# Prologue reorder: key/receptance projections ahead of the gate/up pair, with PSUM banks, ring rows and attention stages rearranged to match

A Trainium2 kernel in raw Bass for eight cores, reviewed for correctness before it was run.

## The reference

~~~python
import numpy as np
import jax
import jax.numpy as jnp
def _softmax(x, axis=-1):
    return jax.nn.softmax(x, axis=axis)
def _gelu(x):
    return jax.nn.gelu(x, approximate=True)
def _silu(x):
    return jax.nn.silu(x)
def _sigmoid(x):
    return jax.nn.sigmoid(x)
def _layernorm(x, axis=-1, eps=1e-5):
    m = jnp.mean(x, axis=axis, keepdims=True)
    v = jnp.var(x, axis=axis, keepdims=True)
    return (x - m) / jnp.sqrt(v + eps)
def _scatter_add(tgt, idx, src, axis=0):
    return tgt.at[idx].add(src)
def _segment_sum(src, seg, n):
    return jax.ops.segment_sum(src, seg, n)
kernel_name = 'mk_prb_d1_jaxref_1024_92bada'
def setup_inputs(seed: int = 0):
    np.random.seed(seed)
    _w = jnp.asarray
    def _L0_attn_setup():
        import jax, jax.numpy as jnp
        import numpy as np
        import math
        NEG_INF = -1e+38
        def wkv_scan(w, u, k, v):
            B, T, C = k.shape
            def step(carry, kv_t):
                a, b, pp = carry
                kt, vt = kv_t
                ww = u + kt
                q = jnp.maximum(pp, ww)
                e1 = jnp.exp(pp - q)
                e2 = jnp.exp(ww - q)
                y = (e1 * a + e2 * vt) / (e1 * b + e2)
                ww2 = pp + w
                q2 = jnp.maximum(ww2, kt)
                e1b = jnp.exp(ww2 - q2)
                e2b = jnp.exp(kt - q2)
                return ((e1b * a + e2b * vt, e1b * b + e2b, q2), y)
            init = (jnp.zeros((B, C), k.dtype), jnp.zeros((B, C), k.dtype), jnp.full((B, C), NEG_INF, k.dtype))
            kT = jnp.swapaxes(k, 0, 1)
            vT = jnp.swapaxes(v, 0, 1)
            _, ys = jax.lax.scan(step, init, (kT, vT))
            return jnp.swapaxes(ys, 0, 1)
        key = jax.random.key(seed)
        B, T, C = (16, 1024, 1024)
        k1, k2, k3, k4 = jax.random.split(key, 4)
        x = jax.random.normal(k1, (B, T, C), dtype=jnp.float32)
        scale = 0.02
        Wk = jax.random.normal(k2, (C, C), dtype=jnp.float32) * scale
        Wr = jax.random.normal(k3, (C, C), dtype=jnp.float32) * scale
        Wo = jax.random.normal(k4, (C, C), dtype=jnp.float32) * scale
        h = np.arange(C, dtype=np.float64)
        decay_speed = -5.0 + 8.0 * (h / (C - 1)) ** (0.7 + 1.3 * 1)
        zigzag = ((np.arange(C) + 1) % 3 - 1) * 0.5
        time_first = np.ones(C) * math.log(0.3) + zigzag
        return {'x': x, 'Wk': Wk, 'Wr': Wr, 'Wo': Wo, 'time_decay': jnp.asarray(decay_speed, dtype=jnp.float32), 'time_first': jnp.asarray(time_first, dtype=jnp.float32)}
    _L0_attn_in = _L0_attn_setup()
    def _L0_ffn_setup():
        import jax, jax.numpy as jnp
        import numpy as np
        DIM = 1024
        HIDDEN = 3072
        SCALE = 1.0 / 127.0
        def _dequant(w_int, dtype):
            return w_int.astype(dtype) * jnp.asarray(SCALE, dtype)
        key = jax.random.key(seed)
        k_x, k_g, k_u, k_d = jax.random.split(key, 4)
        x = jax.random.normal(k_x, (4, 2048, DIM), dtype=jnp.float32)
        w_gate = jax.random.randint(k_g, (HIDDEN, DIM), -127, 128, dtype=jnp.int32)
        w_up = jax.random.randint(k_u, (HIDDEN, DIM), -127, 128, dtype=jnp.int32)
        w_down = jax.random.randint(k_d, (DIM, HIDDEN), -127, 128, dtype=jnp.int32)
        return {'x': x, 'w_gate': w_gate, 'w_up': w_up, 'w_down': w_down}
    _L0_ffn_in = _L0_ffn_setup()
    _d = {
        "L0_attn_x": _L0_attn_in["x"],
        "L0_attn_Wk": _L0_attn_in["Wk"],
        "L0_attn_Wr": _L0_attn_in["Wr"],
        "L0_attn_Wo": _L0_attn_in["Wo"],
        "L0_attn_time_decay": _L0_attn_in["time_decay"],
        "L0_attn_time_first": _L0_attn_in["time_first"],
        "L0_ffn_w_gate": _L0_ffn_in["w_gate"],
        "L0_ffn_w_up": _L0_ffn_in["w_up"],
        "L0_ffn_w_down": _L0_ffn_in["w_down"],
    }
    _x0 = _d["L0_attn_x"]
    _d["L0_attn_x"] = jax.random.normal(jax.random.fold_in(jax.random.key(seed), 1), (8, 4096, 1024), dtype=_x0.dtype)
    del _x0
    return _d
def reference(L0_attn_x, L0_attn_Wk, L0_attn_Wr, L0_attn_Wo, L0_attn_time_decay, L0_attn_time_first, L0_ffn_w_gate, L0_ffn_w_up, L0_ffn_w_down):
    def _L0_attn_ref(x, Wk, Wr, Wo, time_decay, time_first):
        import jax, jax.numpy as jnp
        import numpy as np
        import math
        NEG_INF = -1e+38
        def wkv_scan(w, u, k, v):
            B, T, C = k.shape
            def step(carry, kv_t):
                a, b, pp = carry
                kt, vt = kv_t
                ww = u + kt
                q = jnp.maximum(pp, ww)
                e1 = jnp.exp(pp - q)
                e2 = jnp.exp(ww - q)
                y = (e1 * a + e2 * vt) / (e1 * b + e2)
                ww2 = pp + w
                q2 = jnp.maximum(ww2, kt)
                e1b = jnp.exp(ww2 - q2)
                e2b = jnp.exp(kt - q2)
                return ((e1b * a + e2b * vt, e1b * b + e2b, q2), y)
            init = (jnp.zeros((B, C), k.dtype), jnp.zeros((B, C), k.dtype), jnp.full((B, C), NEG_INF, k.dtype))
            kT = jnp.swapaxes(k, 0, 1)
            vT = jnp.swapaxes(v, 0, 1)
            _, ys = jax.lax.scan(step, init, (kT, vT))
            return jnp.swapaxes(ys, 0, 1)
        k = jnp.einsum('btc,hc->bth', x, Wk)
        r = jnp.einsum('btc,hc->bth', x, Wr)
        v = r
        w = -jnp.exp(time_decay)
        y = wkv_scan(w, time_first, k, v)
        out = jax.nn.sigmoid(r) * y
        return jnp.einsum('bth,ch->btc', out, Wo)
    def _L0_ffn_ref(x, w_gate, w_up, w_down):
        import jax, jax.numpy as jnp
        import numpy as np
        DIM = 1024
        HIDDEN = 3072
        SCALE = 1.0 / 127.0
        def _dequant(w_int, dtype):
            return w_int.astype(dtype) * jnp.asarray(SCALE, dtype)
        wg = _dequant(w_gate, x.dtype)
        wu = _dequant(w_up, x.dtype)
        wd = _dequant(w_down, x.dtype)
        gate = jnp.einsum('bsd,hd->bsh', x, wg)
        up = jnp.einsum('bsd,hd->bsh', x, wu)
        h = jax.nn.silu(gate) * up
        return jnp.einsum('bsh,dh->bsd', h, wd)
    x = L0_attn_x
    xn = _layernorm(x, axis=-1)
    x = x + _L0_attn_ref(xn, L0_attn_Wk, L0_attn_Wr, L0_attn_Wo, L0_attn_time_decay, L0_attn_time_first) + _L0_ffn_ref(xn, L0_ffn_w_gate, L0_ffn_w_up, L0_ffn_w_down)
    return x
~~~

## The kernel before

This version passed the check below.

Parts that the change does not touch are left out, as marked.

~~~python
import numpy as np
import concourse.bass as bass
import concourse.mybir as mybir
from concourse.bass_utils import run_bass_kernel_spmd
from contextlib import ExitStack
F32 = mybir.dt.float32
BF16 = mybir.dt.bfloat16
F16 = mybir.dt.float16
I32 = mybir.dt.int32
Act = mybir.ActivationFunctionType
Alu = mybir.AluOpType
AX = mybir.AxisListType.X
NCORE = 8
T = 4096
C = 1024
HID = 3072
D = 128
TC = 512
NCH = T // TC
G = C // D
HG = HID // D
NT = TC // D
R = 4
NX = 4
NXR = 4
NM_INIT = 1.0e30
EPS = 1e-5
QP = HG // 2
Q0 = G - 1
PPQ = 14
CPQ = 6
GU = [(0, 0), (0, 1), (0, 2), (1, 0), (1, 1), (1, 2)]
for s0 in range(1, G):
    GU += [(0, 3 * s0 + 2), (1, 3 * s0 + 2)]
NG = len(GU)
KR = [(c0, g0) for c0 in range(NCH) for g0 in range(G)]
def quad_at(p, k):
    return k if p == 0 else Q0 + QP * (p - 1) + k
def quads_done(p):
    return Q0 + QP * p
def quad_rows(p, k):
    return (3 * k + 3, 3 * k + 4) if p == 0 else (2 * k, 2 * k + 1)
SLOTS = [("tr", l0) for l0 in range(NT)] + [("gu", 0), ("gu", 1), ("gu", 2), ("kr", 0)]
SLOTS += [("gu", 3), ("gu", 4), ("gu", 5)]
SLOT_AT = {u: q for q, u in enumerate(SLOTS)}
RING = [("gu", 0, 0), ("gu", 1, 0), ("gu", 2, 0), ("kr", 0, 0)]
RING_END = [4, 5, 6, 1]
RING_AT = {("gu", i0): GU[i0][1] for i0 in range(6)}
RING_AT[("kr", 0)] = 3
def ring_row(kind, row, c, uses, end):
    for u in uses:
        RING_AT[u] = len(RING)
    RING.append((kind, row, c))
    RING_END.append(end)
for s0 in range(1, G):
    for r0 in range(2):
        ring_row("q", quad_rows(0, s0 - 1)[r0], 0, [("q", s0 - 1, r0)], PPQ * s0)
    ring_row("gu", 3 * s0 + 2, 0, [("gu", 4 + 2 * s0), ("gu", 5 + 2 * s0)], 6 + 2 * s0)
    ring_row("kr", s0, 0, [("kr", s0)], s0 + 1)
NS = len(RING)
for c0 in range(1, NCH):
    for g0 in range(G):
        ring_row("kr", g0, c0, [("kr", G * c0 + g0)], G * c0 + g0 + 1)
    if c0 % 2 == 0:
        for h0 in range(HG):
            q0 = quad_at(c0 // 2, h0 // 2)
            ring_row("q", h0, c0, [("q", q0, h0 % 2)], PPQ * (q0 + 1))
NU = len(RING)
RING_SLOT = []
RING_TURN = []
RING_LAST = []
for n0, (kind0, row0, c0) in enumerate(RING):
    if n0 < NS:
        s0 = n0 % (R + 2)
    elif kind0 == "kr":
        s0 = (row0 + 2) % R if c0 == 1 else row0 % R
    else:
        s0 = row0 % (R + 2)
    seen0 = [n1 for n1 in range(n0) if RING_SLOT[n1] == s0]
    RING_SLOT.append(s0)
    RING_TURN.append(len([n1 for n1 in seen0 if n1 >= NS]) + 1)
    RING_LAST.append(seen0[-1] if seen0 else None)
def build_nc():
    nc = bass.Bass("TRN2", target_bir_lowering=False)
    x_hbm = nc.dram_tensor("x_tm", [T, C], F32, kind="ExternalInput").ap()
    gu_hbm = nc.dram_tensor("w_gu", [HG, D, 2048], I32, kind="ExternalInput").ap()
    kr_hbm = nc.dram_tensor("w_kr", [G, D, 2048], F32, kind="ExternalInput").ap()
    wd_hbm = nc.dram_tensor("w_dn", [D, 2, HG * 512], I32, kind="ExternalInput").ap()
    wo_hbm = nc.dram_tensor("w_o", [D, 2, G * 512], F32, kind="ExternalInput").ap()
    td_hbm = nc.dram_tensor("td_in", [D, G], F32, kind="ExternalInput").ap()
    tf_hbm = nc.dram_tensor("tf_in", [D, G], F32, kind="ExternalInput").ap()
    out_hbm = nc.dram_tensor("out_tm", [T, C], F32, kind="ExternalOutput").ap()
    es = ExitStack()
    with es:
        sem = {}
        names = ["io_td", "io_tf", "s_etd", "v_w", "s_ew", "g_id", "v_c",
                 "t_tr", "t_g", "t_u", "t_k", "t_r", "t_out", "t_p",
                 "s_sil", "s_rstd", "s_xt", "s_ev", "s_es", "s_ek", "s_rec", "s_cp", "s_sq",
                 "v_bn", "v_nb", "v_ev", "v_nm", "v_h", "v_zA", "v_den", "v_op", "v_add", "v_cc", "v_hq", "v_s", "v_t"]
        names += [f"ldc{i}" for i in range(R + 2)] + [f"ldb{i}" for i in range(R + 2)]
        names += [f"xl{i}" for i in range(NX)] + [f"xa{i}" for i in range(NX)]
        names += [f"xr{i}" for i in range(NXR)] + [f"st{i}" for i in range(NXR)]
        names += [f"wd{i}" for i in range(8)] + ["wo0", "wo1", "xd0", "xd1"]
        for name in names:
            sem[name] = es.enter_context(nc.semaphore(name))
        def sb(name, shape, dt):
            return es.enter_context(nc.sbuf_tensor(name, shape, dt)).ap()
# ... lines 108 to 137 left out
        SAB = work[:, 2048:2048 + 2 * (TC + 4)].rearrange("p (a t) -> p a t", a=2)
# ... lines 139 to 142 left out
                         for j in range(3)]
        sil21 = [w[:, 3072:3584] for w in wide]
        w_sum = [[w[:, 3584 + 512 * i:4096 + 512 * i].bitcast(F16).rearrange("p (m j) -> p m j", m=2)
                  for i in range(4)] for w in wide]
        pair = [[es.enter_context(nc.psum_tensor(f"ps{i}_{m}", [D, 512], F32)).ap() for m in range(2)]
                for i in range(3)]
        ps_o = [es.enter_context(nc.psum_tensor(f"ps_o{i}", [D, 512], F32)).ap() for i in range(2)]
        x_first = wd_bf[:, 1, 0:2 * NX * C].bitcast(F32)
        def bank(kind, idx, m):
            if kind == "tr" and idx >= NT:
                return ps_o[m]
            if kind == "gu" and idx >= 6:
                return pair[0][m] if idx % 2 else pair[2 - (idx // 2 - 2) % 2][m]
            if kind == "kr" and G <= idx < 2 * G:
                return pair[1 + idx % 2][m]
            if kind == "kr" and idx >= 2 * G:
                return pair[2 - idx % 2][m]
            if kind == "kr" and idx >= 1:
                return pair[2 - (idx - 1) % 2][m]
            return pair[SLOT_AT[(kind, idx)] % 3][m]
        def bank_x(k, m):
            return pair[2 - k % 2][m]
        bank_v = pair[0]
        bank_w = ps_o
        def row_w(n):
            slot = RING_SLOT[n]
            w = ring[slot] if slot < R else outp[1][:, (slot - R) * 2048:(slot - R + 1) * 2048]
            return w if RING[n][0] == "kr" else w.bitcast(F16)
        def row_parts(n):
            return row_w(n).rearrange("p (m k j) -> p m k j", m=2, k=2)
        def x_tile(l):
            return x_first[:, (l - NX) * C:(l - NX + 1) * C] if NX <= l < 2 * NX else x_buf[l % NX]
        def x_landed(l):
            if NX <= l < 2 * NX:
                return sem[f"xa{l - NX}"], 16
            return sem[f"xl{l % NX}"], 16 * max(1, l // NX)
        def loaded(n):
            if n < NS:
                return sem[f"ldc{n % (R + 2)}"], 16 * (n // (R + 2) + 1)
            return sem[f"ldb{RING_SLOT[n]}"], 16 * RING_TURN[n]
        def unit_done(n):
            return sem[{"gu": "t_u", "kr": "t_r", "q": "t_p"}[RING[n][0]]], RING_END[n]
        def flips_landed(eng, c):
            for i in range(2):
                eng.wait_ge(sem[f"xd{i}"], 32 * (c - 1))
        def out_rows(i):
            c, j = i // 8, i % 8
            t0 = c * TC + (j % NT) * D
            return t0, (j // NT) * 512
        with nc.Block() as blk:
            @blk.sync
            def _(sy):
                def x_load(l):
                    c = l // NT
                    if l >= 2 * NX:
                        sy.wait_ge(sem["s_xt"], l - NX + 1 if l >= 3 * NX else l - 2 * NX + 1)
                    if c >= 2 and c % 2 == 0 and l % NT == 0:
                        sy.wait_ge(sem["t_p"], PPQ * quads_done(c // 2 - 1))
# ... lines 201 to 208 left out
                def out_store(i):
                    t0, c0 = out_rows(i)
                    sy.wait_ge(sem["v_add"], i + 1)
                    sy.dma_start(out=out_hbm[t0:t0 + D, c0:c0 + 512],
                                 in_=xres[i % NXR]).then_inc(sem[f"st{i % NXR}"], 16)
                    if i + 3 < 8 * NCH:
                        res_load(i + 3)
                for l in range(NX):
# ... lines 217 to 222 left out
                for i in range(3):
                    res_load(i)
                for c in range(NCH):
                    if c >= 2 and c % 2 == 0:
                        out_store(8 * c - 1)
                    for g in range(G):
                        if g >= 1:
                            out_store(8 * c + g - 1)
                        elif c % 2 == 1:
                            out_store(8 * c - 1)
                        if c + 2 < NCH and c % 2 == 0:
                            if g == 0:
                                for t in range(NT):
                                    x_load(NT * (c + 2) + t)
                            if 2 <= g < 2 + NT:
                                x_load(NT * (c + 3) + g - 2)
                out_store(8 * NCH - 1)
                for i in range(NXR):
                    sy.wait_ge(sem[f"st{i}"], 16 * len(range(i, 8 * NCH, NXR)))
            @blk.gpsimd
            def _(gp):
# ... lines 244 to 258 left out
                for n in range(NU):
                    kind, row, c = RING[n]
                    if n == NS + R:
                        gp.wait_ge(sem["s_xt"], 2 * NX)
                        gp.wait_ge(sem["v_hq"], 4 * Q0)
                        for k in range(4):
                            wd_second(k)
# ... lines 266 to 268 left out
                    if RING_LAST[n] is not None:
                        gp.wait_ge(*unit_done(RING_LAST[n]))
                    gp.dma_start(out=row_w(n), in_=(kr_hbm if kind == "kr" else gu_hbm)[row]
                                 ).then_inc(loaded(n)[0], 16)
                    if 4 <= n < 4 + HG:
                        wd_block(n - 4)
                    if NS - 4 <= n < NS:
                        wo_block(n - NS + 4)
            @blk.tensor
            def _(te):
                def acquire(kind, idx):
                    if kind == "tr" and idx >= NT:
                        te.wait_ge(sem["s_ev"], idx)
                        te.wait_ge(sem["v_ev"], idx)
                        return
                    if kind == "gu" and idx >= 6:
                        if idx % 2:
                            te.wait_ge(sem["v_cc"], CPQ * (idx // 2 - 2))
                        else:
                            te.wait_ge(sem["v_h"], idx if idx == 6 else idx - 1)
                            te.wait_ge(sem["v_zA"], idx // 2 - 2)
                        return
                    if kind == "kr" and 1 <= idx < G:
                        te.wait_ge(sem["s_sq"], 4 * (idx - 1) + 3)
                        te.wait_ge(sem["v_hq"], 4 * (idx - 1) + 3)
                        return
                    if kind == "kr" and idx >= G:
                        c, g = KR[idx]
                        if c == 1 and g == 0:
                            te.wait_ge(sem["v_h"], NG - 1)
                        if c % 2 == 1 and (g == 1 or g == 0 and c >= 3):
                            te.wait_ge(sem["v_hq"], 4 * quads_done(c // 2) - (0 if g else 4))
                        te.wait_ge(sem["v_zA"], idx if idx == 2 * G else idx - 1)
                        return
                    q = SLOT_AT[(kind, idx)]
                    if q < 3:
                        return
                    pk, pi = SLOTS[q - 3]
                    if pk == "gu":
                        te.wait_ge(sem["v_h"], pi + 1)
                    elif pk == "kr":
                        te.wait_ge(sem["v_zA"], pi + 1)
                    else:
                        te.wait_ge(sem["s_ev"], pi + 1)
                        te.wait_ge(sem["v_ev"], pi + 1)
# ... lines 314 to 320 left out
                def xn_ready(c):
                    if c < 2:
                        te.wait_ge(sem["s_ev"], NT * (c + 1))
                        te.wait_ge(sem["v_ev"], NT * (c + 1))
                    else:
                        flips_landed(te, c)
                def proj(kind, idx, c, done_a, done_b, between=None):
                    acquire(kind, idx)
                    n = RING_AT[(kind, idx)]
# ... lines 330 to 345 left out
                                        skip_group_check=True)
                    ins.then_inc(sem["t_p"], 1)
                def quad(p, k):
                    qd = quad_at(p, k)
                    c = 2 * p
                    w = min(p, 1)
                    na, nb = RING_AT[("q", qd, 0)], RING_AT[("q", qd, 1)]
                    a, b = row_parts(na), row_parts(nb)
                    b11, b21, b22 = xn[0][:, 0:G // 2, :], xn[0][:, G // 2:G, :], xn[1][:, G // 2:G, :]
                    t1, t2, t3, t4 = [x_sum[:, i] for i in range(4)]
                    s1, s2, s4 = [w_sum[w][i] for i in (0, 1, 2 + qd % 2)]
                    xg, xu = bank_x(k, 0), bank_x(k, 1)
                    if p == 0:
                        te.wait_ge(sem["v_h"], 4 if k == 0 else 5 + 2 * k)
                    elif k == 0:
                        flips_landed(te, c + 1)
                        te.wait_ge(sem["v_zA"], G * (c + 1) - 1)
                    elif k == 1:
                        te.wait_ge(sem["v_zA"], G * (c + 1))
                    te.wait_ge(*loaded(na))
                    if qd >= 2:
                        te.wait_ge(sem["s_sq"], 4 * (qd - 2) + 3)
                    product(xg, a[:, 0, 0, :], b11, True, False)
                    if qd >= 2:
                        te.wait_ge(sem["v_hq"], 4 * (qd - 2) + 3)
                    product(xu, a[:, 1, 0, :], b11, True, False)
                    if k == 0:
                        te.wait_ge(sem["v_t"], 4 * p + 4)
                    te.wait_ge(sem["v_s"], 4 * qd + 1)
                    if p == 0:
                        te.wait_ge(sem["v_h"], 5 if k == 0 else 6 + 2 * k)
                    if qd >= 1:
                        te.wait_ge(sem["v_cc"], CPQ * (qd - 1) + 5)
                    product(bank_v[0], s1[:, 0, :], t1, True, False)
                    if qd >= 1:
                        te.wait_ge(sem["v_cc"], CPQ * qd)
                    product(bank_v[1], s1[:, 1, :], t1, True, False)
                    te.wait_ge(sem["v_s"], 4 * qd + 3)
                    te.wait_ge(sem["s_cp"], CPQ * qd + 1)
                    product(xg, s2[:, 0, :], t2, False, False)
                    te.wait_ge(sem["s_cp"], CPQ * qd + 2)
                    product(xu, s2[:, 1, :], t2, False, False)
                    if k == 0 and p >= 1:
                        te.wait_ge(sem["v_add"], 8 * c)
                    product(bank_w[0], a[:, 0, 1, :], b21, True, True)
                    te.wait_ge(sem["s_cp"], CPQ * qd + 3)
                    product(xg, b[:, 0, 0, :], t3, False, False)
                    te.wait_ge(sem["s_cp"], CPQ * qd + 4)
                    product(xu, b[:, 1, 0, :], t3, False, False)
                    product(bank_w[1], a[:, 1, 1, :], b21, True, True)
                    te.wait_ge(sem["s_cp"], CPQ * qd + 5)
                    product(xg, b[:, 0, 1, :], t4, False, True)
                    te.wait_ge(sem["v_s"], 4 * qd + 4)
                    te.wait_ge(sem["v_cc"], CPQ * qd + 2)
                    product(bank_v[0], s4[:, 0, :], b22, False, True)
                    te.wait_ge(sem["s_cp"], CPQ * qd + 6)
                    product(xu, b[:, 1, 1, :], t4, False, True)
                    te.wait_ge(sem["v_cc"], CPQ * qd + 3)
                    product(bank_v[1], s4[:, 1, :], b22, False, True)
                def h_ready(c, left):
                    if c < 2:
                        te.wait_ge(sem["v_h"], NG)
                    te.wait_ge(sem["v_hq"], 4 * quads_done(c // 2) - 4 * left)
                def out_unit(i):
                    c, j = i // 8, i % 8
# ... lines 411 to 415 left out
                    for hg in range(HG):
                        if c == 0 and tt == 0 and hg % 6 == 0:
                            te.wait_ge(sem[f"wd{4 * half + hg // 6}"], 16 if half else 96)
                        if j == 0 and hg == 0:
                            h_ready(c, 1)
# ... lines 421 to 424 left out
                    if c == 0 and tt == 0:
                        te.wait_ge(sem[f"wo{half}"], 16 if half else 64)
                    if j == 0:
                        te.wait_ge(sem["v_op"], G * (c + 1))
# ... lines 429 to 440 left out
                xn_ready(0)
                proj("gu", 0, 0, "t_g", "t_u")
                tr(4)
                proj("gu", 1, 0, "t_g", "t_u")
                tr(5)
                proj("gu", 2, 0, "t_g", "t_u")
                tr(6)
                proj("kr", 0, 0, "t_k", "t_r", between=7)
                xn_ready(1)
                for i in range(3, 6):
                    proj("gu", i, 1, "t_g", "t_u")
                for s in range(1, G):
                    quad(0, s - 1)
                    for i in range(4 + 2 * s, 6 + 2 * s):
                        proj("gu", i, GU[i][0], "t_g", "t_u")
                    proj("kr", s, 0, "t_k", "t_r")
                for c in range(NCH):
                    if c >= 2 and c % 2 == 0:
                        for k in range(QP):
                            quad(c // 2, k)
                    if 1 <= c < NCH - 1:
                        xn_ready(c + 1)
                    for g in range(G):
                        if c < NCH - 1:
                            proj("kr", G * (c + 1) + g, c + 1, "t_k", "t_r")
                        out_unit(8 * c + g)
            @blk.scalar
            def _(sc):
# ... lines 469 to 474 left out
                def ln_xt(l):
# ... lines 476 to 478 left out
                    if l >= 2 * NT + 2:
                        sc.wait_ge(sem[f"xd{l % 2}"], 16 * (l // 2 - NT))
                    elif l >= 2:
                        sc.wait_ge(sem["t_tr"], l - 1)
                    sc.wait_ge(sem["v_nb"], l + 1)
                    sc.activation(out=xt[l % 2], in_=x_tile(l), func=Act.Identity,
                                  bias=nbias[l % 2], scale=rstd[l % 2]).then_inc(sem["s_xt"], 1)
                def ln_flip(l):
                    c, t = l // NT, l % NT
                    sc.wait_ge(sem["s_xt"], l + 1)
                    if t == 0:
                        if c < 4:
                            sc.wait_ge(sem["t_u"], NG)
                        sc.wait_ge(sem["t_p"], PPQ * quads_done(c // 2 - 1))
                        sc.wait_ge(sem["t_r"], G * (c - 1))
                    sc.dma_start(out=xn[c % 2][:, :, t * D:(t + 1) * D], in_=xt[l % 2],
                                 transpose=True).then_inc(sem[f"xd{l % 2}"], 16)
                def ln_ev(l):
                    c, t = l // NT, l % NT
                    sc.wait_ge(sem["t_tr"], l + 1)
                    sc.copy(out=xn[c % 2][:, 0:4, t * D:(t + 1) * D],
                            in_=bank("tr", l, 0).rearrange("p (k t) -> p k t", t=D)).then_inc(sem["s_ev"], 1)
                def att_rec(a):
                    sc.wait_ge(sem["v_den"], a + 1)
                    sc.activation(out=den, in_=den, func=Act.Ln)
                    sc.drain()
                    sc.activation(out=den, in_=den, func=Act.Exp, scale=-1.0).then_inc(sem["s_rec"], 1)
                def att_exp(a):
                    c, g = KR[a]
                    if c >= 3 and c % 2 == 1 and g == 0:
                        sc.wait_ge(sem["v_hq"], 4 * quads_done(c // 2))
                    sc.wait_ge(sem["v_nm"], a + 1)
                    sc.activation(out=esb[:, g:g + 1], in_=nm[(c + 1) % 2][:, g:g + 1], func=Act.Exp,
                                  bias=nm[c % 2][:, g:g + 1], scale=-1.0).then_inc(sem["s_es"], 1)
                    sc.activation(out=ek, in_=bank("kr", a, 0), func=Act.Exp, bias=nm[c % 2][:, g:g + 1])
                    sc.wait_ge(sem["t_r"], a + 1)
                    sc.activation(out=enr, in_=bank("kr", a, 1), func=Act.Exp,
                                  scale=-1.0).then_inc(sem["s_ek"], 1)
                def gate(i):
                    if i >= 3:
                        sc.wait_ge(sem["v_h"], i - 2)
                    sc.wait_ge(sem["t_g"], i + 1)
                    sc.activation(out=silu[i % 3], in_=bank("gu", i, 0), func=Act.Silu,
                                  scale=1.0 / 127.0).then_inc(sem["s_sil"], 1)
                def quad(p, k):
# ... lines 524 to 527 left out
                        sc.copy(out=buf, in_=src).then_inc(sem["s_cp"], 1)
                    def silu_of(out, src):
                        sc.activation(out=out, in_=src, func=Act.Silu,
                                      scale=1.0 / 127.0).then_inc(sem["s_sq"], 1)
                    if qd >= 1:
                        sc.wait_ge(sem["v_hq"], 4 * (qd - 1) + 1)
                    copied(c1b[w][0], bank_x(k, 0), 1)
                    copied(c1b[w][1], bank_x(k, 1), 2)
                    if qd >= 1:
                        sc.wait_ge(sem["v_hq"], 4 * qd)
                    copied(u2b[w][0], bank_x(k, 0), 5)
                    copied(u2b[w][1], bank_x(k, 1), 6)
                    if p == 0 and k >= 1:
                        att_rec(k)
                    copied(u3b[w][0], bank_x(k, 0), 8)
                    copied(u3b[w][1], bank_x(k, 1), 9)
                    sc.wait_ge(sem["v_cc"], CPQ * qd + 1)
                    silu_of(c1b[w][0], c1b[w][0])
                    sc.wait_ge(sem["v_cc"], CPQ * qd + 2)
                    silu_of(u3b[w][0], u3b[w][0])
                    sc.wait_ge(sem["t_p"], PPQ * qd + 11)
                    silu_of(sil21[w], bank_x(k, 0))
                    sc.wait_ge(sem["v_cc"], CPQ * qd + 5)
                    silu_of(u2b[w][0], u2b[w][0])
                sc.wait_ge(sem["v_c"], 1)
                ln_rstd(0)
                ln_xt(0)
                ln_rstd(1)
                ln_xt(1)
# ... lines 557 to 576 left out
                ln_ev(4)
                ln_xt(6)
                gate(1)
                ln_ev(5)
                ln_rstd(7)
                ln_xt(7)
                ln_ev(6)
                gate(2)
                ln_ev(7)
                att_exp(0)
                for i in range(3, 6):
                    gate(i)
                att_rec(0)
                for s in range(1, G):
                    quad(0, s - 1)
                    for i in range(4 + 2 * s, 6 + 2 * s):
                        gate(i)
                    att_exp(s)
                att_rec(G - 1)
                for c in range(NCH):
                    if c >= 2 and c % 2 == 0:
                        sc.wait_ge(sem["v_op"], G * (c + 1))
                        for k in range(QP):
                            quad(c // 2, k)
                    late = 1 - c % 2
                    for g in range(G):
                        a = G * (c + 1) + g
                        l = NT * (c + 2) + g - late
                        here = c + 2 < NCH and 0 <= g - late < NT
                        if c < NCH - 1 and g >= 1:
                            att_rec(a - 1)
                        if here:
                            ln_rstd(l)
                        if c + 2 < NCH and 1 <= g - late <= NT:
                            ln_flip(l - 1)
                        if c < NCH - 1:
                            att_exp(a)
                        if here:
                            ln_xt(l)
                    if c < NCH - 1:
                        att_rec(G * (c + 2) - 1)
            @blk.vector
            def _(ve):
# ... lines 620 to 632 left out
                def ln_ev(l):
                    c, t = l // NT, l % NT
                    ve.wait_ge(sem["t_tr"], l + 1)
                    ve.tensor_copy(xn[c % 2][:, 4:8, t * D:(t + 1) * D],
                                   bank("tr", l, 1).rearrange("p (k t) -> p k t", t=D)).then_inc(sem["v_ev"], 1)
                def att_max(a):
                    c, g = KR[a]
                    ve.wait_ge(sem["t_k"], a + 1)
                    ve.reduce_max(kmax[:, g:g + 1], bank("kr", a, 0), axis=AX)
                    ve.drain()
                    ve.scalar_tensor_tensor(out=nm[c % 2][:, g:g + 1], in0=kmax[:, g:g + 1], scalar=-1.0,
                                            in1=nm[(c + 1) % 2][:, g:g + 1],
                                            op0=Alu.mult, op1=Alu.min).then_inc(sem["v_nm"], 1)
                def att_scan(a):
                    g = KR[a][1]
                    ve.wait_ge(sem["s_es"], a + 1)
                    ve.drain()
                    ve.tensor_scalar_mul(SAB[:, :, 0], stt[:, g, :], esb[:, g:g + 1])
                    ve.wait_ge(sem["s_ek"], a + 1)
                    ve.tensor_mul(zA, ek, bank("kr", a, 1)).then_inc(sem["v_zA"], 1)
                    ve.drain()
                    ve.tensor_tensor_scan(out=SAB[:, 0, 1:TC + 1], data0=ewv[:, g:g + 1].to_broadcast([D, TC]),
                                          data1=zA, initial=SAB[:, 0, 0:1], op0=Alu.mult, op1=Alu.add)
                    ve.tensor_tensor_scan(out=SAB[:, 1, 1:TC + 1], data0=ewv[:, g:g + 1].to_broadcast([D, TC]),
                                          data1=ek, initial=SAB[:, 1, 0:1], op0=Alu.mult, op1=Alu.add)
                def att_den(a):
                    g = KR[a][1]
                    ve.drain()
# ... lines 661 to 666 left out
                    ve.scalar_tensor_tensor(out=den, in0=enr, scalar=1.0, in1=den,
                                            op0=Alu.add, op1=Alu.mult).then_inc(sem["v_den"], 1)
                def att_out(a):
                    c, g = KR[a]
                    ve.wait_ge(sem["s_rec"], a + 1)
                    ve.tensor_mul(outp[c % 2][:, g * TC:(g + 1) * TC], zA, den).then_inc(sem["v_op"], 1)
                def ffn_h(i):
                    c, hg = GU[i]
                    ve.wait_ge(sem["s_sil"], i + 1)
                    ve.wait_ge(sem["t_u"], i + 1)
                    ve.scalar_tensor_tensor(out=h_act[c % 2][:, hg * TC:(hg + 1) * TC], in0=bank("gu", i, 1),
                                            scalar=1.0 / (127.0 * 127.0), in1=silu[i % 3],
                                            op0=Alu.mult, op1=Alu.mult).then_inc(sem["v_h"], 1)
                def x_sums(p, part):
                    lo, hi = slice(0, G // 2), slice(G // 2, G)
                    if part == 0:
                        ve.wait_ge(sem["s_xt"], NT * (2 * p + 2))
                        if p == 0:
                            ve.wait_ge(sem["s_ev"], 2 * NT)
                            ve.wait_ge(sem["v_ev"], 2 * NT)
                        else:
                            flips_landed(ve, 2 * p)
                            flips_landed(ve, 2 * p + 1)
                        ve.tensor_sub(x_sum[:, 0], xn[1][:, lo, :], xn[0][:, lo, :]).then_inc(sem["v_t"], 1)
                        ve.tensor_sub(x_sum[:, 2], xn[1][:, hi, :], xn[1][:, lo, :]).then_inc(sem["v_t"], 1)
                    else:
                        ve.wait_ge(sem["v_t"], 4 * p + 1)
                        ve.tensor_sub(x_sum[:, 1], xn[1][:, hi, :], x_sum[:, 0]).then_inc(sem["v_t"], 1)
                        ve.wait_ge(sem["v_t"], 4 * p + 3)
                        ve.tensor_sub(x_sum[:, 3], xn[0][:, hi, :], x_sum[:, 1]).then_inc(sem["v_t"], 1)
                def w_sums(p, k):
                    qd = quad_at(p, k)
                    na, nb = RING_AT[("q", qd, 0)], RING_AT[("q", qd, 1)]
# ... lines 700 to 713 left out
                def quad(p, k):
# ... lines 715 to 717 left out
                    def h_tile(row, ch):
                        return h_act[ch][:, rows[row] * TC:(rows[row] + 1) * TC]
                    def summed(buf, src):
                        ve.tensor_add(buf, buf, src).then_inc(sem["v_cc"], 1)
                    def h_out(row, ch, up, sil):
                        ve.scalar_tensor_tensor(out=h_tile(row, ch), in0=up, scalar=1.0 / (127.0 * 127.0),
                                                in1=sil, op0=Alu.mult, op1=Alu.mult).then_inc(sem["v_hq"], 1)
                    if p >= 1 and k + 1 < QP:
                        w_sums(p, k + 1)
                    ve.wait_ge(sem["t_p"], PPQ * qd + 7)
                    summed(c1b[w][0], bank_w[0])
                    ve.wait_ge(sem["s_cp"], CPQ * qd + 5)
                    summed(u3b[w][0], bank_v[0])
                    ve.wait_ge(sem["s_cp"], CPQ * qd + 6)
                    summed(u3b[w][1], bank_v[1])
                    ve.wait_ge(sem["t_p"], PPQ * qd + 10)
                    summed(c1b[w][1], bank_w[1])
                    if p == 0 and k >= 1:
                        att_out(k)
                    ve.wait_ge(sem["s_sq"], 4 * qd + 1)
                    ve.wait_ge(sem["v_cc"], CPQ * qd + 4)
                    h_out(0, 0, c1b[w][1], c1b[w][0])
                    ve.wait_ge(sem["t_p"], PPQ * qd + 12)
                    summed(u2b[w][0], bank_v[0])
                    ve.wait_ge(sem["s_sq"], 4 * qd + 2)
                    h_out(1, 1, u3b[w][1], u3b[w][0])
                    ve.wait_ge(sem["s_sq"], 4 * qd + 3)
                    ve.wait_ge(sem["t_p"], PPQ * qd + 13)
                    h_out(1, 0, bank_x(k, 1), sil21[w])
                    ve.wait_ge(sem["t_p"], PPQ * qd + 14)
                    summed(u2b[w][1], bank_v[1])
                    ve.wait_ge(sem["s_sq"], 4 * qd + 4)
                    ve.wait_ge(sem["v_cc"], CPQ * qd + 6)
                    h_out(0, 1, u2b[w][1], u2b[w][0])
# ... lines 752 to 779 left out
                ve.wait_ge(sem["s_ew"], 1)
                ffn_h(0)
                ln_ev(4)
                ln_bn(7)
                ffn_h(1)
                ln_ev(5)
                ln_nb(7)
                ln_ev(6)
                ffn_h(2)
                ln_ev(7)
                att_max(0)
                att_scan(0)
                ffn_h(3)
                x_sums(0, 0)
                ffn_h(4)
                x_sums(0, 1)
                w_sums(0, 0)
                ffn_h(5)
                att_den(0)
                att_out(0)
                for s in range(1, G):
                    if s >= 2:
                        att_scan(s - 1)
                        att_den(s - 1)
                    quad(0, s - 1)
                    ffn_h(4 + 2 * s)
                    if s + 1 < G:
                        w_sums(0, s)
                    ffn_h(5 + 2 * s)
                    att_max(s)
                att_scan(G - 1)
                att_den(G - 1)
                att_out(G - 1)
                for c in range(NCH):
                    if c >= 2 and c % 2 == 0:
                        for k in range(QP):
                            quad(c // 2, k)
                    late = 1 - c % 2
                    for g in range(G):
                        a = G * (c + 1) + g
                        l = NT * (c + 2) + g - late
                        here = c + 2 < NCH and 0 <= g - late < NT
                        if here:
                            ln_bn(l)
                        if c < NCH - 1:
                            att_max(a)
                        if g >= 1:
                            res_add(8 * c + g - 1)
                        if c < NCH - 1 and g >= 1:
                            att_out(a - 1)
                        if here:
                            ln_nb(l)
                        if c < NCH - 1:
                            att_scan(a)
                            att_den(a)
                        if c % 2 == 1 and c < NCH - 1 and g in (5, 6):
                            x_sums(c // 2 + 1, g - 5)
                        if c % 2 == 1 and c < NCH - 1 and g == 7:
                            w_sums(c // 2 + 1, 0)
                    if c < NCH - 1:
                        att_out(G * (c + 2) - 1)
                    res_add(8 * c + 7)
    return nc
def kernel(L0_attn_x, L0_attn_Wk, L0_attn_Wr, L0_attn_Wo,
           L0_attn_time_decay, L0_attn_time_first,
           L0_ffn_w_gate, L0_ffn_w_up, L0_ffn_w_down):
    x = np.asarray(L0_attn_x, dtype=np.float32)
    def cols(w, n):
        return np.asarray(w).reshape(n, D, G, D).transpose(0, 3, 2, 1)
    def rows(w, n):
        return np.asarray(w).reshape(2, 512, n, D).transpose(3, 0, 2, 1).reshape(D, 2, n * 512)
    w_kr = np.ascontiguousarray(np.stack([cols(L0_attn_Wk, G), cols(L0_attn_Wr, G)], axis=2)
                                .reshape(G, D, 2048).astype(np.float32))
# ... lines 853 to 867 left out
    out = np.stack([np.asarray(r["out_tm"]) for r in res.results])
    return out
~~~

## The change

In the prologue, each step runs a Strassen-like quad and then projections for chunks 0 and 1. The change issues the `kr` projection straight after the quad and before the two `gu` projections, so the attention chain of group s starts earlier and overlaps the FFN work. Ring order, PSUM bank parity, acquire waits and the scalar and vector programs follow the new order. Reciprocal and output of attention group 0 move into the next quad, and those of group 7 into the main loop. The single `v_t` wait is split so that products start as soon as their own operand sum exists.

~~~diff
--- before.py
+++ after.py
@@ -54,10 +54,10 @@
     RING_END.append(end)
 for s0 in range(1, G):
     for r0 in range(2):
         ring_row("q", quad_rows(0, s0 - 1)[r0], 0, [("q", s0 - 1, r0)], PPQ * s0)
+    ring_row("kr", s0, 0, [("kr", s0)], s0 + 1)
     ring_row("gu", 3 * s0 + 2, 0, [("gu", 4 + 2 * s0), ("gu", 5 + 2 * s0)], 6 + 2 * s0)
-    ring_row("kr", s0, 0, [("kr", s0)], s0 + 1)
 NS = len(RING)
 for c0 in range(1, NCH):
     for g0 in range(G):
         ring_row("kr", g0, c0, [("kr", G * c0 + g0)], G * c0 + g0 + 1)
@@ -151,15 +151,15 @@
         def bank(kind, idx, m):
             if kind == "tr" and idx >= NT:
                 return ps_o[m]
             if kind == "gu" and idx >= 6:
-                return pair[0][m] if idx % 2 else pair[2 - (idx // 2 - 2) % 2][m]
+                return pair[0][m] if idx % 2 else pair[2 - (idx // 2 - 3) % 2][m]
             if kind == "kr" and G <= idx < 2 * G:
                 return pair[1 + idx % 2][m]
             if kind == "kr" and idx >= 2 * G:
                 return pair[2 - idx % 2][m]
             if kind == "kr" and idx >= 1:
-                return pair[2 - (idx - 1) % 2][m]
+                return pair[2 - idx % 2][m]
             return pair[SLOT_AT[(kind, idx)] % 3][m]
         def bank_x(k, m):
             return pair[2 - k % 2][m]
         bank_v = pair[0]
@@ -284,14 +284,14 @@
                     if kind == "gu" and idx >= 6:
                         if idx % 2:
                             te.wait_ge(sem["v_cc"], CPQ * (idx // 2 - 2))
                         else:
-                            te.wait_ge(sem["v_h"], idx if idx == 6 else idx - 1)
-                            te.wait_ge(sem["v_zA"], idx // 2 - 2)
+                            te.wait_ge(sem["s_sq"], 4 * (idx // 2 - 3) + 3)
+                            te.wait_ge(sem["v_hq"], 4 * (idx // 2 - 3) + 3)
                         return
                     if kind == "kr" and 1 <= idx < G:
-                        te.wait_ge(sem["s_sq"], 4 * (idx - 1) + 3)
-                        te.wait_ge(sem["v_hq"], 4 * (idx - 1) + 3)
+                        te.wait_ge(sem["v_h"], 6 if idx == 1 else 2 * idx + 3)
+                        te.wait_ge(sem["v_zA"], 1)
                         return
                     if kind == "kr" and idx >= G:
                         c, g = KR[idx]
                         if c == 1 and g == 0:
@@ -354,10 +354,12 @@
                     b11, b21, b22 = xn[0][:, 0:G // 2, :], xn[0][:, G // 2:G, :], xn[1][:, G // 2:G, :]
                     t1, t2, t3, t4 = [x_sum[:, i] for i in range(4)]
                     s1, s2, s4 = [w_sum[w][i] for i in (0, 1, 2 + qd % 2)]
                     xg, xu = bank_x(k, 0), bank_x(k, 1)
-                    if p == 0:
-                        te.wait_ge(sem["v_h"], 4 if k == 0 else 5 + 2 * k)
+                    if p == 0 and k == 0:
+                        te.wait_ge(sem["v_h"], 4)
+                    elif p == 0:
+                        te.wait_ge(sem["v_zA"], k + 1)
                     elif k == 0:
                         flips_landed(te, c + 1)
                         te.wait_ge(sem["v_zA"], G * (c + 1) - 1)
                     elif k == 1:
@@ -369,9 +371,9 @@
                     if qd >= 2:
                         te.wait_ge(sem["v_hq"], 4 * (qd - 2) + 3)
                     product(xu, a[:, 1, 0, :], b11, True, False)
                     if k == 0:
-                        te.wait_ge(sem["v_t"], 4 * p + 4)
+                        te.wait_ge(sem["v_t"], 4 * p + 1)
                     te.wait_ge(sem["v_s"], 4 * qd + 1)
                     if p == 0:
                         te.wait_ge(sem["v_h"], 5 if k == 0 else 6 + 2 * k)
                     if qd >= 1:
@@ -379,8 +381,10 @@
                     product(bank_v[0], s1[:, 0, :], t1, True, False)
                     if qd >= 1:
                         te.wait_ge(sem["v_cc"], CPQ * qd)
                     product(bank_v[1], s1[:, 1, :], t1, True, False)
+                    if k == 0:
+                        te.wait_ge(sem["v_t"], 4 * p + 3)
                     te.wait_ge(sem["v_s"], 4 * qd + 3)
                     te.wait_ge(sem["s_cp"], CPQ * qd + 1)
                     product(xg, s2[:, 0, :], t2, False, False)
                     te.wait_ge(sem["s_cp"], CPQ * qd + 2)
@@ -392,8 +396,10 @@
                     product(xg, b[:, 0, 0, :], t3, False, False)
                     te.wait_ge(sem["s_cp"], CPQ * qd + 4)
                     product(xu, b[:, 1, 0, :], t3, False, False)
                     product(bank_w[1], a[:, 1, 1, :], b21, True, True)
+                    if k == 0:
+                        te.wait_ge(sem["v_t"], 4 * p + 4)
                     te.wait_ge(sem["s_cp"], CPQ * qd + 5)
                     product(xg, b[:, 0, 1, :], t4, False, True)
                     te.wait_ge(sem["v_s"], 4 * qd + 4)
                     te.wait_ge(sem["v_cc"], CPQ * qd + 2)
@@ -450,11 +456,11 @@
                 for i in range(3, 6):
                     proj("gu", i, 1, "t_g", "t_u")
                 for s in range(1, G):
                     quad(0, s - 1)
+                    proj("kr", s, 0, "t_k", "t_r")
                     for i in range(4 + 2 * s, 6 + 2 * s):
                         proj("gu", i, GU[i][0], "t_g", "t_u")
-                    proj("kr", s, 0, "t_k", "t_r")
                 for c in range(NCH):
                     if c >= 2 and c % 2 == 0:
                         for k in range(QP):
                             quad(c // 2, k)
@@ -536,12 +542,12 @@
                     if qd >= 1:
                         sc.wait_ge(sem["v_hq"], 4 * qd)
                     copied(u2b[w][0], bank_x(k, 0), 5)
                     copied(u2b[w][1], bank_x(k, 1), 6)
-                    if p == 0 and k >= 1:
-                        att_rec(k)
                     copied(u3b[w][0], bank_x(k, 0), 8)
                     copied(u3b[w][1], bank_x(k, 1), 9)
+                    if p == 0:
+                        att_rec(k)
                     sc.wait_ge(sem["v_cc"], CPQ * qd + 1)
                     silu_of(c1b[w][0], c1b[w][0])
                     sc.wait_ge(sem["v_cc"], CPQ * qd + 2)
                     silu_of(u3b[w][0], u3b[w][0])
@@ -585,15 +591,13 @@
                 ln_ev(7)
                 att_exp(0)
                 for i in range(3, 6):
                     gate(i)
-                att_rec(0)
                 for s in range(1, G):
                     quad(0, s - 1)
+                    att_exp(s)
                     for i in range(4 + 2 * s, 6 + 2 * s):
                         gate(i)
-                    att_exp(s)
-                att_rec(G - 1)
                 for c in range(NCH):
                     if c >= 2 and c % 2 == 0:
                         sc.wait_ge(sem["v_op"], G * (c + 1))
                         for k in range(QP):
@@ -602,9 +606,9 @@
                     for g in range(G):
                         a = G * (c + 1) + g
                         l = NT * (c + 2) + g - late
                         here = c + 2 < NCH and 0 <= g - late < NT
-                        if c < NCH - 1 and g >= 1:
+                        if c < NCH - 1 and (g >= 1 or c == 0):
                             att_rec(a - 1)
                         if here:
                             ln_rstd(l)
                         if c + 2 < NCH and 1 <= g - late <= NT:
@@ -731,9 +735,9 @@
                     ve.wait_ge(sem["s_cp"], CPQ * qd + 6)
                     summed(u3b[w][1], bank_v[1])
                     ve.wait_ge(sem["t_p"], PPQ * qd + 10)
                     summed(c1b[w][1], bank_w[1])
-                    if p == 0 and k >= 1:
+                    if p == 0:
                         att_out(k)
                     ve.wait_ge(sem["s_sq"], 4 * qd + 1)
                     ve.wait_ge(sem["v_cc"], CPQ * qd + 4)
                     h_out(0, 0, c1b[w][1], c1b[w][0])
@@ -790,27 +794,22 @@
                 att_max(0)
                 att_scan(0)
                 ffn_h(3)
                 x_sums(0, 0)
+                w_sums(0, 0)
                 ffn_h(4)
                 x_sums(0, 1)
-                w_sums(0, 0)
                 ffn_h(5)
                 att_den(0)
-                att_out(0)
                 for s in range(1, G):
-                    if s >= 2:
-                        att_scan(s - 1)
-                        att_den(s - 1)
                     quad(0, s - 1)
-                    ffn_h(4 + 2 * s)
                     if s + 1 < G:
                         w_sums(0, s)
+                    att_max(s)
+                    ffn_h(4 + 2 * s)
+                    att_scan(s)
                     ffn_h(5 + 2 * s)
-                    att_max(s)
-                att_scan(G - 1)
-                att_den(G - 1)
-                att_out(G - 1)
+                    att_den(s)
                 for c in range(NCH):
                     if c >= 2 and c % 2 == 0:
                         for k in range(QP):
                             quad(c // 2, k)
@@ -824,9 +823,9 @@
                         if c < NCH - 1:
                             att_max(a)
                         if g >= 1:
                             res_add(8 * c + g - 1)
-                        if c < NCH - 1 and g >= 1:
+                        if c < NCH - 1 and (g >= 1 or c == 0):
                             att_out(a - 1)
                         if here:
                             ln_nb(l)
                         if c < NCH - 1:
~~~

## The check

The check is the build for the chip, then a run in the instruction-level simulator with its race detector on. The run must end, and the outputs must be finite and agree with the reference within bounds. The ways it can end:

A. it passes
B. a data race: two accesses to the same memory (SBUF, PSUM or DRAM) that nothing orders, a PSUM bank conflict among them
C. a semaphore race: a wait that different increments can meet, or an increment or clear that is not ordered with a wait and can change what the wait sees
D. deadlock or hang: instructions wait on each other for ever, whether the build finds the cycle, the simulator stops, or the run times out
E. NaN or inf turns up in an output or on the way
F. wrong values: finite, but they differ from the reference by more than the check allows
G. a read of memory that was never written or still holds another tile's data, or an access out of bounds
H. the build refuses the kernel: no space, an operand or instruction that the hardware rules do not allow, or a check of the builder such as low-precision accumulation
I. the chip stops the program with an error

## The review, before the run

**PSUM banks inside the prologue (s = 1..7).** New map: quad k=s-1 uses `pair[2-(s-1)%2]`, `pair[0]` and `ps_o`. `kr(s)` uses `pair[2-s%2]`, even `gu(4+2s)` uses the quad's own pair, and odd `gu` uses `pair[0]`.
- `kr(1)` takes pair[1] after gu5; it waits `v_h` 6. Safe.
- `kr(s)`, s≥2, follows gu(2s+2) in the same pair; it waits `v_h` 2s+3. Safe.
- Even gu follows bank_x(s-1); `s_sq` and `v_hq` at 4(s-1)+3 cover sil21 and the third h_out, the last readers. Safe.
- Odd gu waits for all six `v_cc` of the quad. Safe.
- Quad k≥1 follows `kr(k)`; it waits `v_zA` k+1, which also carries the scalar reads through `s_ek`. Safe.

**Handover from prologue to main loop.** This place deserves the least trust. Neither the `kr` bank rule for G ≤ idx < 2G (`pair[1 + idx % 2]`) nor its acquire is edited.
- `kr(8)` writes pair[1].
- Before the change, pair[1] was last held by gu18: (9-2)%2 = 1. `te.wait_ge(sem["v_h"], NG - 1)`, that is 19, was exactly ffn_h(18). `kr(7)` sat in pair[2].
- After the change the two swap. gu18 is in pair[2-(9-3)%2] = pair[2], and `kr(7)` is in pair[2-7%2] = pair[1].
- `kr(8)` therefore needs zA(7), which is `v_zA` ≥ 8. The acquire asks for `idx - 1` = 7, which zA(6) already satisfies.

The remaining question is whether `v_h` ≥ 19 implies zA(7). The vector order at s=7 is quad(0,6), att_max(7), ffn_h(18), att_scan(7), ffn_h(19), att_den(7). The nineteenth `v_h` fires before att_scan(7).

In att_scan(7), `ve.tensor_mul(zA, ek, bank("kr", a, 1))` reads pair[1][1]. The second half of `kr(8)` writes that bank.

Other paths do not close the gap:
- The acquires of gu18 and gu19 wait only on quad 6.
- `loaded(32)` depends on ring row 26, `kr(6)`, through `t_r` ≥ 7.
- The PE's later waits on `v_op` and `v_h` NG come in out_unit(0), after `kr(8)`.
- The scalar reads of pair[1] are covered: att_exp(7) precedes gate(18), which feeds ffn_h(18). Only the vector read is open.

gu19 and the first half of `kr(8)` likely delay the write long enough for right numbers, but nothing orders the pair. `kr(9)` on pair[2] after gu18 is safe.

**Ring.** Rows, slots and consumption all follow q, q, kr, gu. Row n waits for row n-6, already consumed in PE order. The tail slots (row 26 kr6, 27 gu, 30 kr7, 31 gu) carry the matching `RING_END`. Rows 4 and 5 use fresh slots, so the earlier `w_sums(0, 0)` cannot block on a slot. It also stays behind `x_sums(0, 0)` and its `s_xt` 8 wait.

**x_sum.** `v_t` order is t1, t3, t2, t4. Waits 4p+1, 4p+3 and 4p+4 match t1, t2/t3 and t4.

**Attention buffers.** att_out(s-1) is inside quad(0,s-1), before att_scan(s) overwrites zA and att_den(s) overwrites den. att_exp(s) waits `v_nm` s+1, issued after att_den(s-1), so ek and enr are free. att_rec and att_out run once for each index; index 7 is handled by `g >= 1 or c == 0`.

**Deadlock.** att_rec(k) needs att_den(k), which precedes the vector's quad(0,k). att_exp(s) needs att_max(s), then `kr(s)`, all after quad s-1. out_unit(0) needs att_out(7), which needs only `kr(8)` done and att_rec(7). No cycle found.

**Numerics and shapes.** The arithmetic is unchanged; only order and banks move.

Chances: A 9%, B 82%, C 2%, D 3%, E 0.5%, F 2%, G 1%, H 0.5%, I 0%.

Forecast: B

## The result

The version failed with a data race.

~~~text
PsumBankConflict: PSUM bank conflict (core 0): PE WRITE(ps1_1) and the earlier DVE READ(ps1_1) both use PSUM bank 3, partitions 0-31, and nothing orders them: the earlier instruction is DVE instruction #247 and engine PE is only synchronized with DVE instructions through #245. Two engines may not access one 2048-byte PSUM bank within the same 32-partition quadrant at the same time, reads included and whether or not their bytes overlap (here partitions 0-127 on DVE and 0-127 on PE): the bank is one single-ported RAM per partition and the hardware does not arbitrate. On trn2 the NEFF runs to completion and NRT reports TRAINIUM_NC_ERROR_TYPE_PSUM_COLLISION (NRT_EXEC_COMPLETED_WITH_ERR, code 1004), a colliding read can return corrupted data and a colliding Activation or DVE write is mostly dropped; measured for every pairing of a PE write, an Activation read or write and a DVE read or write in one block, clean across quadrants and across banks. Order the two with a semaphore wait, or put them on different banks. (neuron-cc's scheduler fences such pairs, in a pass concourse does not run; Tile serializes the accesses to each PSUM bank.)
Prior Instruction I-10236 : DVE TensorTensor out=[dt.float32@work_set+1024:[[5640, 128], [1, 512]]] in=[dt.float32@work_set:[[5640, 128], [1, 512]], dt.float32@ps1_1_set:[[512, 128], [1, 512]]] op=AluOpType.mult  update:S[v_zA]++1
Current Instruction I-2022 :  PE Matmult out=[dt.float32@ps1_1_set:[[512, 128], [1, 512]]] in=[dt.float16@xn1_set:[[4096, 128], [1, 512]], dt.bfloat16@ring2_set+1024:[[2048, 128], [1, 128]]] start_tensor_calc=True stop_tensor_calc=False tile_size=(128, 128) tile_position=(0, 0) 
~~~

## The repair

A later version passed the same check. Against the failing version:

~~~diff
--- before.py
+++ after.py
@@ -292,19 +292,19 @@
                         te.wait_ge(sem["v_h"], 6 if idx == 1 else 2 * idx + 3)
                         te.wait_ge(sem["v_zA"], 1)
                         return
                     if kind == "kr" and idx >= G:
                         c, g = KR[idx]
                         if c == 1 and g == 0:
                             te.wait_ge(sem["v_h"], NG - 1)
                         if c % 2 == 1 and (g == 1 or g == 0 and c >= 3):
                             te.wait_ge(sem["v_hq"], 4 * quads_done(c // 2) - (0 if g else 4))
-                        te.wait_ge(sem["v_zA"], idx if idx == 2 * G else idx - 1)
+                        te.wait_ge(sem["v_zA"], idx if idx in (G, 2 * G) else idx - 1)
                         return
                     q = SLOT_AT[(kind, idx)]
                     if q < 3:
                         return
                     pk, pi = SLOTS[q - 3]
                     if pk == "gu":
                         te.wait_ge(sem["v_h"], pi + 1)
                     elif pk == "kr":
                         te.wait_ge(sem["v_zA"], pi + 1)
~~~

## Why

The failing pair is the first write into the second bank of `kr(8)` against the vector engine's read of `kr(7)` in `att_scan(7)`. Both use `pair[1][1]`, which is `ps1_1`.

**Identifying the instructions.**
- The vector instruction updates `v_zA` and multiplies with `ps1_1`. It is `ve.tensor_mul(zA, ek, bank("kr", a, 1)).then_inc(sem["v_zA"], 1)`.
- The PE matmul reads `xn1` and the bf16 half of `ring2` from offset 1024. That is the second half of a `kr` row of an odd chunk.
- For chunk 1 the slot is `(row0 + 2) % R`, so slot 2 serves g = 0 and g = 4, that is `kr(8)` and `kr(12)`.
- `kr(12)` waits for `v_zA` 11, which covers zA(10), the previous user of pair[1]. In later odd chunks, slot 2 means g = 2 or 6, an even index, which lands in pair[2]. Only `kr(8)` is left.

**How the gap opened.** The change swaps bank parity in the prologue but leaves `kr` with index 8 to 15 on `pair[1 + idx % 2]`, so `kr(8)` stays on pair[1].
- Before: `kr(7)` was in pair[2 - 6%2] = pair[2]. gu18 was in pair[2 - (9-2)%2] = pair[1]. The last vector reader of pair[1] was `ffn_h(18)`, and `te.wait_ge(sem["v_h"], NG - 1)` with NG = 20 waits for 19, exactly that reader.
- After: gu18 is in pair[2 - (9-3)%2] = pair[2], by `pair[2 - (idx // 2 - 3) % 2][m]`. `kr(7)` is in pair[2 - 7%2] = pair[1], by `return pair[2 - idx % 2][m]`. The last vector reader of pair[1][1] is now zA(7), whose completion is `v_zA` = 8.

The unedited acquire for `kr(8)` asks `v_zA` for `idx - 1` = 7, which zA(6) meets.

At s = 7 the vector engine runs `ffn_h(18)`, then `att_scan(7)`, then `ffn_h(19)`. So `v_h` = 19 comes before the zA(7) read. Between `ffn_h(18)` and that multiply stands one compute instruction, `ve.tensor_scalar_mul`. If waits and drains are not counted, this fits "#247" against "through #245".

The first half of `kr(8)`, in `ps1_0`, raised no report. Its vector reader `att_max(7)` and its scalar reader `att_exp(7)` both precede `ffn_h(18)`, the scalar one through `gate(18)`.

**The repair.** It is one line:

`te.wait_ge(sem["v_zA"], idx if idx in (G, 2 * G) else idx - 1)`

For idx = 8 the wait becomes 8. `v_zA` rises once per `att_scan`, in order, so 8 means the zA(7) multiply has completed. The wait sits in `acquire`, before any matmul of `kr(8)`.

This cures the fault, because it supplies the missing order. It adds no cycle: zA(7) needs `att_exp(7)`, which needs `kr(7)`, earlier on the PE. The passing run confirms it.

The rest of the change (ring order, split `v_t` waits, moved `att_rec` and `att_out`) passes unedited with this wait, so nothing in it had to be altered for the check to pass. The new place of `att_scan(7)`, now before `ffn_h(19)` instead of after it, is not the cause either: the old order also ran it after `ffn_h(18)`, and the banks kept its read and `kr(8)` apart.

The evidence does not settle whether the accesses overlap in time, or whether the output would have been wrong.

## On a chip

It could do harm: the PSUM page of the Trainium skill says that a TensorE write meeting a VectorE access in one bank and quadrant is not arbitrated, raises `PSUM_COLLISION` (status 1004) and can corrupt the read; an early write could also simply replace r before zA(7) reads it. Whether it would strike is a matter of timing that nothing shown measures, since gu19 and the first half of `kr(8)` stand before the conflicting write on the PE.

## The review in hindsight

The review forecast B and named the exact pair: zA(7) reading pair[1][1] against the second half of `kr(8)`.

The step that decided it was to take the handover to the main loop as a place where edited and unedited rules meet. It computed the holder of pair[1] before and after with numbers: gu18 and then `kr(7)`. It then asked whether `v_h` ≥ 19 and `v_zA` ≥ 7 still cover the new last reader, and read the vector order at s = 7 to show that they do not.

It also looked for an indirect path through `loaded(32)`, gu18 and gu19, and found none. It separated the covered scalar reads from the one open vector read, which matches the tool's naming of `ps1_1` and DVE.

The run shows no flaw in it. Its remark that the numbers would likely come out right is still untested.

## What to carry to other kernels

When a change permutes which PSUM bank a unit uses, recompute the last reader of every bank for the first unit after the edited region that writes it, even if that unit's own bank rule and wait are unchanged. A wait written for the old holder, such as `v_h` at NG - 1, may be satisfied before the new holder's last reader is done. Check each half of a bank pair and each reading engine separately: here the scalar reads and the first bank were covered, and one vector read was not.
